# A change to a kernel

A Trainium2 kernel in raw Bass. Each change is traced through the code before it is run; then its result is given, and at the end why.

## The inputs

From the reference program:

~~~python
kernel_name = 'mk_flamingo_gated_d1_seqx_r4_1fc376'
~~~

The reference program's inputs, by name, type and shape:

~~~text
x: float32 [16, 128, 1024]
ctx_4096: float32 [16, 128, 1024]
mask_1x1xSxS2_ff0: float32 [1, 1, 128, 128]
g_xattn: float32 [1]
g_ffn: float32 [1]
L0_xattn_q_proj_w: float32 [4096, 1024]
L0_xattn_k_proj_w: float32 [1024, 1024]
L0_xattn_v_proj_w: float32 [1024, 1024]
L0_xattn_o_proj_w: float32 [1024, 4096]
L0_xattn_q_norm_w: float32 [128]
L0_xattn_k_norm_w: float32 [128]
L0_ffn_A: float32 [64, 16, 1024]
L0_ffn_B: float32 [64, 1024, 16]
L0_ffn_Wr: float32 [64, 1024]
~~~

## The kernel

This version passes the check below. Parts that the changes do not touch are left out, as marked.

~~~python
import concourse.bass as bass
from concourse import mybir
from contextlib import ExitStack
FP32 = mybir.dt.float32
FP32R = mybir.dt.float32r
ALU = mybir.AluOpType
ACT = mybir.ActivationFunctionType
AX = mybir.AxisListType
P = 128
S = 128
BATCHES = 16
HIDDEN = 1024
KT = HIDDEN // P
# ... lines 14 to 16 left out
TB = 4
BLOCKS = BATCHES // TB
TOK = TB * S
# ... lines 20 to 30 left out
def split_product(nc, out, pairs, first, last):
    done = None
    for i, (w_hi, w_lo, m_hi, m_lo) in enumerate(pairs):
        s, e = first and i == 0, last and i == len(pairs) - 1
# ... lines 35 to 38 left out
class Arena:
    def __init__(self, nc, tag):
        self.nc, self.tag, self.at = nc, tag, -(-nc.sbuf_base // 64) * 64
    def put(self, name, shape, dtype=FP32, over=None):
# ... lines 43 to 45 left out
        at = self.at if over is None else over
        t = self.nc.alloc_sbuf_tensor_at(f"{self.tag}_{name}", shape, dtype, offset=at)
        if over is None:
# ... lines 49 to 55 left out
def attention_phase(nc, ctx, sem, psum, d):
    a = Arena(nc, "at")
    ring = [a.pair(f"ring{s}", [P, UNIT], raw=True) for s in range(RING)]
    cx_hi, cx_lo, cx_raw = a.pair("ctx", [P, KT, TOK], raw=True)
    xn_hi, xn_lo = a.pair("xn", [P, KT, TOK])
    x_rows = a.put("x_rows", [P, TB, HIDDEN])
# ... lines 62 to 80 left out
    stats = a.put("stats", [P, TB, 2, 6])
    mv = a.put("mean_var", [P, TB, 2])
    x_ln, x_seed, x_v, x_t, x_rstd = (a.put("x_" + k, [P, TB]) for k in ("ln", "seed", "v", "t", "rstd"))
    k_ss, k_ln, k_seed, k_v, k_t, k_rstd = (a.put("k_" + k, [P, TB]) for k in ("ss", "ln", "seed", "v", "t", "rstd"))
    q_ss, q_ln, q_seed, q_v, q_t, q_rstd = (a.put("q_" + k, [P, TB]) for k in ("ss", "ln", "seed", "v", "t", "rstd"))
    nmax = a.put("neg_max", [P, TB])
    rsum = a.put("row_sum", [P, TB])
    rinv = a.put("row_inv", [P, TB])
    assert a.at <= nc.sbuf_top, a.at
    bank_a, bank_b, bank_o0, bank_o1, bank_s, bank_t, bank_x, bank_v = psum
    proj = (bank_a, bank_b)
# ... lines 92 to 97 stand in the diff
    row_stats, row_aggr, row_ln, row_seed, row_step, row_norm = (
        sem(k) for k in ("row_stats", "row_aggr", "row_ln", "row_seed", "row_step", "row_norm"))
    xt_done, xn_hi_done, xn_lo_done = sem("xt_done"), sem("xn_hi_done"), sem("xn_lo_done")
    kv_done, q_done, t1_done, s_done, pt_done = sem("kv_done"), sem("q_done"), sem("t1_done"), sem("s_done"), sem("pt_done")
    pv_done, o_done, kt_done = sem("pv_done"), sem("o_done"), sem("kt_done")
    k_squared, v_hi_done, k_copied, v_lo_done, k_seeded, kt_copied = (
        sem("k_squared"), sem("v_hi_done"), sem("k_copied"), sem("v_lo_done"), sem("k_seeded"), sem("kt_copied"))
    q_copied, q_squared, q_seeded = sem("q_copied"), sem("q_squared"), sem("q_seeded")
    rstd_step, k_scaled, v_moved = sem("rstd_step"), sem("k_scaled"), sem("v_moved")
    s_masked, s_max, p_exp, p_inv, p_norm = sem("s_masked"), sem("s_max"), sem("p_exp"), sem("p_inv"), sem("p_norm")
    pt_hi_done, pt_lo_done, ot_hi_done, ot_lo_done, acc_add = (
        sem("pt_hi_done"), sem("pt_lo_done"), sem("ot_hi_done"), sem("ot_lo_done"), sem("acc_add"))
    act_step = sem("act_step")
    vector_waited, pool_waited = sem("vector_waited"), sem("pool_waited")
    CONSTS = 5
# ... lines 113 to 115 left out
        return n * 25 + 5 * (item + 1)
    SPLIT_FIRST = {0: 3, 1: 4, 2: 5, 7: 6, 8: 7, 9: 8}
    SPLIT_LATER = {i: i + 3 + FIRST_UNITS - UPG for i in range(10)}
    xt_banks = (bank_v, bank_t, bank_o0, bank_o1)
    def ctx_part(t, half, i):
        return t[:, 2 * i:2 * i + 2, half * 2 * S:(half + 1) * 2 * S]
    @block.sync
    def _(sp):
        def unit(slot, src):
            sp.dma_start(ring[slot][2][:, :], src).then_inc(unit_raw[slot], 16)
        def load_ctx(b):
# ... lines 127 to 132 stand in the diff
        def x_in(b, i):
            sp.wait_ge(x2t_out, b * 64 + 16 * (i + 1))
            sp.dma_start(acc[:, 2 * i:2 * i + 2, :], d.x_t[b + 1, :, 2 * i:2 * i + 2, :]).then_inc(acc_raw, 16)
        def group(b, g, o_of, first=False, second=False, last=False):
            n = b * GROUPS + g
            sp.wait_ge(q_done, n * 4 - 1)
            unit(1, d.w_kv[g, 0])
            unit(2, d.w_kv[g, 1])
            if second:
                x_in(b - 1, 1)
                x2_out(b - 1, 2)
# ... lines 144 to 155 left out
            sp.wait_ge(q_done, n * 4 + 1)
            unit(3, d.w_o[o_of, 2])
            if last:
                load_ctx(b + 1)
            sp.wait_ge(o_done, n * 8 - 6)
            unit(4, d.w_q[g, 3])
            if first:
                x2_out(b - 1, 0)
            sp.wait_ge(q_done, n * 4 + 2)
            unit(0, d.w_o[o_of, 3])
            if first:
# ... lines 167 to 180 stand in the diff
        for i in range(4):
            sp.dma_start(acc[:, 2 * i:2 * i + 2, :], d.x_t[0, :, 2 * i:2 * i + 2, :]).then_inc(acc_raw, 16)
        sp.wait_ge(kv_done, 2)
        unit(0, d.w_q[0, 3])
        group(0, 1, 0)
        with sp.Fori(0, BLOCKS - 1) as b:
            sp.wait_ge(xt_done, b * KT + KT)
            sp.dma_start(x_rows[:, :, :], d.x_rows[b + 1]).then_inc(rows_raw, 16)
            with sp.Fori(2, GROUPS - 1) as g:
                group(b, g, g - 1)
            group(b, GROUPS - 1, GROUPS - 2, last=True)
            group(b + 1, 0, GROUPS - 1, first=True)
# ... lines 193 to 197 left out
        sp.wait_ge(q_done, n * 4 - 1)
        unit(1, d.w_o[GROUPS - 1, 0])
        unit(2, d.w_o[GROUPS - 1, 1])
        sp.wait_ge(q_done, n * 4)
        unit(3, d.w_o[GROUPS - 1, 2])
        unit(4, d.w_o[GROUPS - 1, 3])
        for i in range(4):
            x2_out(b, i)
        sp.wait_ge(x2t_out, BLOCKS * 64)
    @block.tensor
    def _(pe):
# ... lines 209 to 221 stand in the diff
                                         kt == 0, kt == KT - 1)
            done.then_inc(kv_done, 1)
        def query(j, w, xn_before=None):
            for kt in range(KT):
                if xn_before is not None:
                    pe.wait_ge(xn_lo_done, xn_before + (kt + 1))
                cols = slice(kt * P, kt * P + P)
                done = split_product(nc, proj[j % 2][:, :], [(w[0][:, cols], w[1][:, cols], xn_hi[:, kt, :], xn_lo[:, kt, :])],
                                     kt == 0, kt == KT - 1)
            done.then_inc(q_done, 1)
        def query_rows(n, j):
            pe.wait_ge(q_copied, n * 4 + (j + 1))
            if j:
                pe.wait_ge(q_squared, n * 4 + j)
# ... lines 236 to 258 left out
        def weighted_values(n, xn_before=None):
            pe.wait_ge(pt_lo_done, n * 4 + 4)
            for t, bank in enumerate((bank_v, bank_t, bank_o0, bank_o1)):
                if xn_before is not None:
# ... lines 263 to 265 left out
                if t == 2:
                    pe.wait_ge(acc_add, n * 8 + 8)
                done = split_product(nc, bank[:, :], [(
# ... lines 269 to 272 left out
        def output(n, c, w):
            bank = (bank_o0, bank_o1)[c % 2]
            if c < 2:
                pe.wait_ge(ot_lo_done, n * 4 + 4)
            else:
                pe.wait_ge(acc_add, n * 8 + (c + 7))
            pairs = []
            for h in range(GH):
                cols = slice((c % 2) * 512 + h * P, (c % 2) * 512 + h * P + P)
                pairs.append((w[0][:, cols], w[1][:, cols],
                              ot_hi[:, h, :, :].rearrange("p t q -> p (t q)"), ot_lo[:, h, :, :].rearrange("p t q -> p (t q)")))
            split_product(nc, bank[:, :], pairs, True, True).then_inc(o_done, 1)
        def group(b, g, first=False, only=False):
            n = b * GROUPS + g
            c = 0 if only else FIRST_UNITS - UPG
# ... lines 288 to 306 stand in the diff
                k = c + 2 + (j if only else 2 * j)
                if j == 1:
                    pe.wait_ge(v_lo_done, n * 2 + 2)
                query(j, w_ready(b, g, k), new_xn if j == 0 else None)
                if not only:
                    w = w_ready(b, g, k + 1)
                    output(n - 1, 2 * j, w)
                query_rows(n, j)
                if j == 0:
                    key_columns(n)
                if not only and j < 3:
                    output(n - 1, 2 * j + 1, w)
                if j:
                    probs_columns(n, j - 1)
                scores(n, j)
            if not only:
# ... lines 323 to 339 stand in the diff
                group(b, g)
            group(b + 1, 0, first=True)
        with pe.Fori(1, GROUPS) as g:
            group(BLOCKS - 1, g)
        n = BLOCKS * GROUPS - 1
        probs_columns(n, 3)
        weighted_values(n)
        for c in range(8):
            if c % 2 == 0:
                w = w_ready(BLOCKS - 1, GROUPS, c // 2 - 4)
            output(n, c, w)
    @block.scalar
    def _(act):
        def split(b, g, c):
            act.wait_ge(unit_raw[c % RING], b * (16 * UPB // RING) + g * (16 * UPG // RING) + 16 * (c // RING + 1))
            nc.scalar.copy(ring[c % RING][0][:, :], ring[c % RING][2][:, :]).then_inc(unit_hi, 1)
        def values_half(n, half):
            act.wait_ge(kv_done, n * 2 + (half + 1))
            bank = proj[half][:, :].rearrange("p (t c) -> p t c", c=256)
            for i in range(2):
                last = nc.scalar.activation(k_sq[:, 2 * half + i, :], bank[:, i, 0:128], ACT.Square,
                                            accum_out=k_ss[:, 2 * half + i:2 * half + i + 1])
            last.then_inc(k_squared, 1)
            nc.scalar.copy(vn_hi[:, 2 * half:2 * half + 2, :], bank[:, :, 128:256]).then_inc(v_hi_done, 1)
# ... lines 364 to 366 left out
        def heads_high(n):
            for t, bank in enumerate((bank_v, bank_t, bank_o0, bank_o1)):
                act.wait_ge(pv_done, n * 4 + (t + 1))
                nc.scalar.copy(ot_hi[:, :, t, :], bank[:, :].rearrange("p (h q) -> p h q", q=S)).then_inc(ot_hi_done, 1)
        def query_copied(n, j):
            act.wait_ge(q_done, n * 4 + (j + 1))
            nc.scalar.copy(qt[j % 2][:, :, :], proj[j % 2][:, :].rearrange("p (t q) -> p t q", q=S)).then_inc(q_copied, 1)
        def query_squares(n, j):
            act.wait_ge(t1_done, n * 4 + (j + 1))
            for t in range(TB):
                last = nc.scalar.activation(bank_t[:, t * S:t * S + S], bank_t[:, t * S:t * S + S], ACT.Square, accum_out=q_ss[:, t:t + 1])
            last.then_inc(q_squared, 1)
            act.wait_ge(q_squared, n * 4 + (j + 1))
# ... lines 380 to 388 stand in the diff
            nc.scalar.activation(x_ln[:, :], mv[:, :, 1], ACT.Ln, bias=eps[:, :]).then_inc(row_ln, 1)
            act.wait_ge(row_ln, b + 1)
            nc.scalar.activation(x_seed[:, :], x_ln[:, :], ACT.Exp, scale=-0.5).then_inc(row_seed, 1)
        def columns_high(b, kts):
            for kt in kts:
                act.wait_ge(xt_done, b * KT + (kt + 1))
                nc.scalar.copy(xn_hi[:, kt, :], xt_banks[kt % 4][:, :]).then_inc(xn_hi_done, 1)
        def exps(n, j):
            act.wait_ge(s_max, n * 4 + (j + 1))
            for t in range(TB):
                last = nc.scalar.activation(pr[:, t, :], sm[:, t, :], ACT.Exp, bias=nmax[:, t:t + 1], accum_out=rsum[:, t:t + 1])
            last.then_inc(p_exp, 1)
        def group(b, g, first=False, only=False, last=False):
            n = b * GROUPS + g
            where = SPLIT_FIRST if only else SPLIT_LATER
            def split_at(place):
# ... lines 405 to 419 stand in the diff
            nc.scalar.activation(k_ln[:, :], k_ss[:, :], ACT.Ln, bias=eps[:, :], scale=1.0 / HEAD_DIM).then_inc(act_step, 1)
            act.wait_ge(act_step, n * 5 + 1)
# ... lines 422 to 430 stand in the diff
            query_squares(n, 0)
            act.wait_ge(kt_done, n + 1)
            nc.scalar.activation(kt_sb[:, :, :], bank_x[:, :].rearrange("p (t q) -> p t q", q=S), ACT.Copy,
                                 scale=kw[:, :]).then_inc(kt_copied, 1)
            split_at(3)
            exps(n, 0)
            for j in (1, 2, 3):
                query_copied(n, j)
                split_at(2 * j + 2)
                query_squares(n, j)
                probs_high(n, j - 1)
                split_at(2 * j + 3)
                exps(n, j)
# ... lines 444 to 452 stand in the diff
        row_seeds(0)
        split(0, 0, 2)
        group(0, 0, first=True, only=True)
        with act.Fori(0, BLOCKS - 1) as b:
            with act.Fori(1, GROUPS - 1) as g:
                group(b, g)
            group(b, GROUPS - 1, last=True)
            group(b + 1, 0, first=True)
        with act.Fori(1, GROUPS) as g:
            group(BLOCKS - 1, g)
# ... lines 463 to 467 left out
    def _(dve):
        def split(b, g, c):
            hi, lo, raw = ring[c % RING]
            dve.wait_ge(unit_hi, b * UPB + g * UPG + (c + 1))
            nc.vector.tensor_tensor(lo[:, :], raw[:, :], hi[:, :].bitcast(FP32), ALU.subtract).then_inc(unit_lo, 1)
        def low(out, whole, hi):
            return nc.vector.tensor_tensor(out, whole, hi.bitcast(FP32), ALU.subtract)
        def alone():
            dve.sem_inc(vector_waited, 1)
        def values_half(n, half):
            bank = proj[half][:, :].rearrange("p (t c) -> p t c", c=256)
            dve.wait_ge(v_hi_done, n * 2 + (half + 1))
            nc.vector.tensor_copy(k_sb[:, 2 * half:2 * half + 2, :], bank[:, :, 0:128]).then_inc(k_copied, 1)
            low(vn_lo[:, 2 * half:2 * half + 2, :], bank[:, :, 128:256],
                vn_hi[:, 2 * half:2 * half + 2, :]).then_inc(v_lo_done, 1)
# ... lines 483 to 485 left out
        def heads_low(n):
            for t, bank in enumerate((bank_v, bank_t, bank_o0, bank_o1)):
                dve.wait_ge(ot_hi_done, n * 4 + (t + 1))
                low(ot_lo[:, :, t, :], bank[:, :].rearrange("p (h q) -> p h q", q=S), ot_hi[:, :, t, :]).then_inc(ot_lo_done, 1)
        def add_output(n, c):
            dve.wait_ge(o_done, n * 8 + (c + 1))
            nc.vector.scalar_tensor_tensor(acc[:, c, :], (bank_o0, bank_o1)[c % 2][:, :], tgx[:, :], acc[:, c, :],
                                           ALU.mult, ALU.add).then_inc(acc_add, 1)
        def softmax_max(n, j):
            dve.wait_ge(s_done, n * 4 + (j + 1))
            dve.wait_ge(rstd_step, newton_after(n, QUERIES + j))
            for t in range(TB):
                last = nc.vector.scalar_tensor_tensor(sm[:, t, :], bank_s[:, t * S:t * S + S], q_rstd[:, t:t + 1], mask[:, :],
                                                      ALU.mult, ALU.add)
            last.then_inc(s_masked, 1)
            dve.wait_ge(s_masked, n * 4 + (j + 1))
            nc.vector.tensor_reduce(nmax[:, :], sm[:, :, :], AX.X, ALU.max, negate=True).then_inc(s_max, 1)
        def softmax_norm(n, j):
            dve.wait_ge(p_exp, n * 4 + (j + 1))
            nc.vector.reciprocal(rinv[:, :], rsum[:, :]).then_inc(p_inv, 1)
# ... lines 506 to 518 stand in the diff
            last.then_inc(row_stats, 1)
            dve.wait_ge(row_stats, b * TB + (t + 1))
            alone()
            nc.vector.bn_aggr(mv[:, t, :], stats[:, t, :, :].rearrange("p i s -> p (i s)")).then_inc(row_aggr, 1)
        def normalise_rows(b, t):
            dve.wait_ge(row_step, b * 5 + 5)
            nc.vector.tensor_scalar(x_rows[:, t, :], x_rows[:, t, :], mv[:, t, 0:1], x_rstd[:, t:t + 1],
                                    ALU.subtract, ALU.mult).then_inc(row_norm, 1)
        def columns_low(b, kts):
            for kt in kts:
                dve.wait_ge(xn_hi_done, b * KT + (kt + 1))
                low(xn_lo[:, kt, :], xt_banks[kt % 4][:, :], xn_hi[:, kt, :]).then_inc(xn_lo_done, 1)
        def group(b, g, first=False, only=False, last=False):
            n = b * GROUPS + g
            where = SPLIT_FIRST if only else SPLIT_LATER
            def split_at(place):
                if place in where:
                    split(b, g, where[place])
            if last:
# ... lines 538 to 560 stand in the diff
                dve.wait_ge(acc_raw, b * 64 + 64 if not first else b * 64)
                add_output(n - 1, 0)
                add_output(n - 1, 1)
            softmax_max(n, 0)
            split_at(3)
            softmax_norm(n, 0)
            for j in (1, 2, 3):
                if not only:
                    add_output(n - 1, 2 * j)
                    if j < 3:
                        add_output(n - 1, 2 * j + 1)
                split_at(2 * j + 2)
                probs_low(n, j - 1)
                softmax_max(n, j)
                split_at(2 * j + 3)
                softmax_norm(n, j)
                if last and j < 3:
                    normalise_rows(b + 1, 2 * j - 2)
                    context_low(b + 1, j - 1)
                    normalise_rows(b + 1, 2 * j - 1)
# ... lines 581 to 591 stand in the diff
        dve.wait_ge(gate_tanh, 1)
        nc.vector.tensor_copy(rinv[:, 0:1], tgx[:, :]).then_inc(acc_add, 8)
        for t in range(TB):
            normalise_rows(0, t)
        split(0, 0, 2)
        group(0, 0, first=True, only=True)
        with dve.Fori(0, BLOCKS - 1) as b:
            with dve.Fori(1, GROUPS - 1) as g:
                group(b, g)
            group(b, GROUPS - 1, last=True)
            group(b + 1, 0, first=True)
# ... lines 603 to 608 left out
        for c in range(8):
            add_output(n, c)
    @block.gpsimd
    def _(pool):
        def alone():
            pool.sem_inc(pool_waited, 1)
        def newton(ss, scale, seed, v, t, out, step, after):
# ... lines 616 to 620 left out
            alone()
# ... lines 622 to 624 left out
        def rows(b):
            pool.wait_ge(row_seed, b + 1)
            alone()
            newton(mv[:, :, 1], 1.0, x_seed, x_v, x_t, x_rstd, row_step, b * 5 + 5)
        def group(b, g, last=False):
            n = b * GROUPS + g
            pool.wait_ge(k_seeded, n + 1)
            alone()
# ... lines 633 to 640 left out
            for j in range(GH):
                pool.wait_ge(q_seeded, n * 4 + (j + 1))
                alone()
                newton(q_ss[:, :], 1.0 / HEAD_DIM, q_seed, q_v, q_t, q_rstd, rstd_step, newton_after(n, QUERIES + j))
                if j == 0:
                    pool.wait_ge(v_lo_done, n * 2 + 2)
                    alone()
# ... lines 648 to 658 left out
def ffn_phase(nc, ctx, sem, psum, d):
# ... lines 660 to 675 left out
    g_rep = [a.put(f"gates_of_ranks{i}", [P, TOK]) for i in range(2)]
# ... lines 677 to 682 left out
    bank_h, bank_e, bank_x = psum[0:4], psum[4:6], psum[6:8]
    prep_banks = (bank_x[0], bank_x[1], bank_e[0], bank_e[1])
    const_in, x2_ln_in, x2_res_in, y_out = sem("f_const_in"), sem("x2_ln_in"), sem("x2_res_in"), sem("y_out")
    unit_raw = [sem(f"f_unit_raw{s}") for s in range(FFN_RING)]
    gate_tanh, gate_set, gates_zero = sem("f_gate_tanh"), sem("f_gate_set"), sem("gates_zero")
    unit_hi, unit_lo, router_hi, router_lo = sem("f_unit_hi"), sem("f_unit_lo"), sem("router_hi"), sem("router_lo")
    tt_done, row_stats, row_aggr, row_ln, row_seed, row_norm, rstd_step = (
        sem(k) for k in ("tt_done", "f_row_stats", "f_row_aggr", "row_ln", "f_row_seed", "f_row_norm", "f_rstd_step"))
    xt_done, xn_hi_done, xn_lo_done = sem("f_xt_done"), sem("f_xn_hi_done"), sem("f_xn_lo_done")
    r_done, sct_copied, st_done, gate_step, gate_max, gate_exp, gates_done = (
        sem(k) for k in ("r_done", "sct_copied", "st_done", "gate_step", "gate_max", "gate_exp", "gates_done"))
    gt_done, gt_hi_done, gt_lo_done = sem("gt_done"), sem("gt_hi_done"), sem("gt_lo_done")
    h_done, e_done, g_copied, hg_done, hg_hi_done, hg_lo_done = (
        sem(k) for k in ("h_done", "e_done", "g_copied", "hg_done", "hg_hi_done", "hg_lo_done"))
    y_done, y_add = sem("y_done"), sem("y_add")
    vector_waited, pool_waited = sem("f_vector_waited"), sem("f_pool_waited")
    CONSTS = 5
# ... lines 700 to 703 left out
    def _(sp):
        def unit(k, src):
            sp.dma_start(ring[k % FFN_RING][2][:, :], src).then_inc(unit_raw[k % FFN_RING], 16)
        def do_block(b, last):
            for c in range(FFN_RING, KT):
                sp.wait_ge(h_done, b * KT + (c - 3))
# ... lines 710 to 713 left out
            for c in range(FFN_RING):
                sp.wait_ge(h_done, b * KT + (c + 5))
                unit(c, d.w_b[c])
            for c in range(KT):
# ... lines 718 to 720 left out
                elif not last:
# ... lines 722 to 728 left out
        sp.dma_start(g_in[:, :], d.g_f).then_inc(const_in, 16)
        sp.dma_start(ident[:, :], d.ident).then_inc(const_in, 16)
        sp.dma_start(eps[:, :], d.eps).then_inc(const_in, 16)
        sp.dma_start(expand_in[:, :, :], d.expand).then_inc(const_in, 16)
        sp.dma_start(wr_raw[:, :, :], d.w_r.rearrange("p (k o) -> p k o", k=KT)).then_inc(const_in, 16)
# ... lines 734 to 740 left out
    def _(pe):
        def token_rows(b, t):
# ... lines 743 to 745 left out
                pe.wait_ge(row_norm, b * TB + (t - 1))
            for kt in range(KT):
                bank = prep_banks[2 * (t % 2) + kt // 4]
                done = nc.tensor.transpose(bank[:, (kt % 4) * P:(kt % 4) * P + P], x2_ln[:, kt, t * S:t * S + S], ident[:, :])
            done.then_inc(tt_done, 1)
        def hidden_columns(b, kts):
            for kt in kts:
                if kt == 0:
                    pe.wait_ge(row_norm, b * TB + TB)
                if kt >= 4:
                    pe.wait_ge(xn_lo_done, b * KT + (kt - 3))
# ... lines 757 to 764 stand in the diff
                                     kt == 0, kt == KT - 1)
            done.then_inc(done_sem, 1)
# ... lines 767 to 779 stand in the diff
            if c >= 2:
                pe.wait_ge(g_copied, b * KT + (c - 1))
            nc.tensor.matmul(bank_e[c % 2][:, :], expand[:, c, :], gt_hi[:, :], start=True, stop=False)
            nc.tensor.matmul(bank_e[c % 2][:, :], expand[:, c, :], gt_lo[:, :], start=False, stop=True).then_inc(e_done, 1)
        def output(b, o):
            w = w_ready(b, KT + o)
            if o >= 2:
                pe.wait_ge(y_add, b * KT + (KT + o - 1))
            else:
                pe.wait_ge(hg_done, b * KT + (5 + o))
            for c in range(KT):
                if o == 0:
                    pe.wait_ge(hg_lo_done, b * KT + (c + 1))
                done = split_product(nc, bank_h[o % 2][:, :], [(w[0][:, c, :], w[1][:, c, :], hg_hi[:, c, :], hg_lo[:, c, :])],
                                     c == 0, c == KT - 1)
            done.then_inc(y_done, 1)
        def do_block(b, last):
            times_xn(bank_h[3], (wr_hi, wr_lo), r_done, b)
            ranks(b, 0)
            pe.wait_ge(sct_copied, b + 1)
            for t in range(TB):
                done = nc.tensor.transpose(bank_x[0][:, t * P:t * P + P], sct[:, t, :], ident[:, :])
            done.then_inc(st_done, 1)
            ranks(b, 1)
            ranks(b, 2)
            pe.wait_ge(gates_done, b + 1)
# ... lines 806 to 819 stand in the diff
                    output(b, o)
                return
# ... lines 822 to 836 stand in the diff
        hidden_columns(0, range(KT))
        pe.wait_ge(router_lo, 1)
        with pe.Fori(0, BLOCKS - 1) as b:
            do_block(b, last=False)
        do_block(BLOCKS - 1, last=True)
    @block.scalar
    def _(act):
        def split(b, k):
            act.wait_ge(unit_raw[k % FFN_RING], b * (16 * UNITS // FFN_RING) + 16 * (k // FFN_RING + 1))
            nc.scalar.copy(ring[k % FFN_RING][0][:, :], ring[k % FFN_RING][2][:, :]).then_inc(unit_hi, 1)
        def row_seeds(b, t):
# ... lines 848 to 851 left out
        def columns_high(b, kts):
            for kt in kts:
                act.wait_ge(xt_done, b * KT + (kt + 1))
                nc.scalar.copy(xn_hi[:, kt, :], prep_banks[kt % 4][:, :]).then_inc(xn_hi_done, 1)
# ... lines 856 to 861 left out
        def do_block(b, last):
            act.wait_ge(r_done, b + 1)
            nc.scalar.copy(sct[:, :, :], bank_h[3][:, :].rearrange("p (t q) -> p t q", q=S)).then_inc(sct_copied, 1)
# ... lines 865 to 877 left out
                if c < 5:
                    split(b, c + 4)
            split(b, 9)
            gated_high(b, 7)
            split(b, 10)
            split(b, 11)
            if last:
                for k in range(12, UNITS):
                    split(b, k)
                return
# ... lines 888 to 901 stand in the diff
        act.preload_act_table_set("natural_log_exp_and_others")
        for t in range(TB):
            row_seeds(0, t)
        nc.scalar.copy(wr_hi[:, :, :], wr_raw[:, :, :]).then_inc(router_hi, 1)
        nc.scalar.copy(expand[:, :, :], expand_in[:, :, :]).then_inc(router_hi, 1)
        split(0, 0)
        columns_high(0, range(KT))
        split(0, 1)
        with act.Fori(0, BLOCKS - 1) as b:
            do_block(b, last=False)
        do_block(BLOCKS - 1, last=True)
    @block.vector
    def _(dve):
        def low(out, whole, hi):
            return nc.vector.tensor_tensor(out, whole, hi.bitcast(FP32), ALU.subtract)
        def alone():
            dve.sem_inc(vector_waited, 1)
        def split(b, k):
            hi, lo, raw = ring[k % FFN_RING]
            dve.wait_ge(unit_hi, b * UNITS + (k + 1))
            low(lo[:, :], raw[:, :], hi[:, :]).then_inc(unit_lo, 1)
        def row_statistics(b, t):
            dve.wait_ge(tt_done, b * TB + (t + 1))
            for i in range(2):
                done = nc.vector.bn_stats(stats[:, t, i, :], prep_banks[2 * (t % 2) + i][:, :])
            done.then_inc(row_stats, 1)
            dve.wait_ge(row_stats, b * TB + (t + 1))
            alone()
            nc.vector.bn_aggr(mv[:, t, :], stats[:, t, :, :].rearrange("p i s -> p (i s)")).then_inc(row_aggr, 1)
# ... lines 931 to 936 left out
        def columns_low(b, kts):
            for kt in kts:
                dve.wait_ge(xn_hi_done, b * KT + (kt + 1))
                low(xn_lo[:, kt, :], prep_banks[kt % 4][:, :], xn_hi[:, kt, :]).then_inc(xn_lo_done, 1)
        def choose(b):
# ... lines 942 to 945 left out
            alone()
# ... lines 947 to 950 left out
            alone()
# ... lines 952 to 956 left out
            alone()
# ... lines 958 to 961 left out
            alone()
# ... lines 963 to 967 left out
        def gate_softmax(b):
            step = b * GATE_STEPS
            dve.wait_ge(gate_exp, b + 1)
            dve.wait_ge(gate_step, step + 6)
            nc.vector.tensor_tensor(w1[:, :, :], ex[:, :, :], sel[:, :, :], ALU.mult).then_inc(gate_step, 1)
            dve.wait_ge(gate_step, step + 7)
            nc.vector.tensor_reduce(g_sum[:, :], w1[:, :, :], AX.X, ALU.add).then_inc(gate_step, 1)
            dve.wait_ge(gate_step, step + 8)
            nc.vector.reciprocal(g_inv[:, :], g_sum[:, :]).then_inc(gate_set, 1)
            dve.wait_ge(gate_set, b + 2)
# ... lines 978 to 983 stand in the diff
            low(hg_lo[:, c, :], hg[c % 2][:, :], hg_hi[:, c, :]).then_inc(hg_lo_done, 1)
        def add_output(b, o):
            dve.wait_ge(y_done, b * KT + (o + 1))
            if o == 0:
                dve.wait_ge(x2_res_in, b * 16 + 16)
            nc.vector.scalar_tensor_tensor(x2_res[:, o, :], bank_h[o % 2][:, :], tg2[:, :], x2_res[:, o, :],
                                           ALU.mult, ALU.add).then_inc(y_add, 1)
        def do_block(b, last):
            split(b, 2)
            choose(b)
# ... lines 994 to 1006 left out
            add_output(b, 0)
            if last:
                for o in range(1, KT):
                    if o < 5:
                        split(b, 11 + o)
                    add_output(b, o)
                return
            row_statistics(b + 1, 0)
            row_statistics(b + 1, 1)
            normalise_rows(b + 1, 0)
# ... lines 1017 to 1038 stand in the diff
        dve.wait_ge(gate_set, 1)
        nc.vector.memset(gates[:, :, EXPERTS:], 0.0).then_inc(y_add, KT)
        row_statistics(0, 0)
        row_statistics(0, 1)
        normalise_rows(0, 0)
        normalise_rows(0, 1)
        row_statistics(0, 2)
        row_statistics(0, 3)
        normalise_rows(0, 2)
        normalise_rows(0, 3)
        dve.wait_ge(router_hi, 2)
        low(wr_lo[:, :, :], wr_raw[:, :, :], wr_hi[:, :, :]).then_inc(router_lo, 1)
        split(0, 0)
        columns_low(0, range(KT))
# ... lines 1053 to 1057 left out
    def _(pool):
        def alone():
            pool.sem_inc(pool_waited, 1)
        def newton(b, t):
# ... lines 1062 to 1064 left out
            alone()
# ... lines 1066 to 1070 left out
            alone()
# ... lines 1072 to 1077 left out
def build(nc, d):
    with ExitStack() as ctx:
        psum = [ctx.enter_context(nc.psum_tensor(f"bank{i}", [P, 512], FP32)) for i in range(8)]
# ... lines 1081 to 1083 left out
def lay_out(i):
# ... lines 1085 to 1098 left out
    out = {
        "x_rows": x.reshape(BLOCKS, TB, P, HIDDEN).transpose(0, 2, 1, 3),
        "x_t": columns(x), "ctx_t": columns(c),
# ... lines 1102 to 1113 left out
class Declared:
    def __init__(self, nc, arrays):
        def arg(name):
            return nc.dram_tensor(f"in_{name}", arrays[name].shape, FP32, kind="ExternalInput").ap()
        self.x_rows = arg("x_rows")
        self.x_t = arg("x_t")
        self.ctx_t = arg("ctx_t")
# ... lines 1121 to 1145 left out
~~~

## The check

Each version is built for the chip and then run in the instruction-level simulator with its race detector on. The run must end, and the outputs must be finite and agree with the reference within bounds. A version can fail by a data race, a semaphore race, a deadlock, NaN or inf, wrong values, a read of memory that it has not written, or a refusal by the build. The simulator fills memory that was never written with NaN and refuses most reads of bytes that still belong to an earlier tile.

## Change 1, to the kernel above

~~~diff
--- before.py
+++ after.py
@@ -92,6 +92,8 @@
     const_in = sem("const_in")
     unit_raw = [sem(f"unit_raw{s}") for s in range(RING)]
     ctx_raw = [sem(f"ctx_raw{half}") for half in range(2)]
+    first_ctx_raw = [sem(f"first_ctx_raw{i}") for i in range(8)]
+    first_rows_raw = [sem(f"first_rows_raw{t}") for t in range(TB)]
     rows_raw, acc_raw, x2t_out = sem("rows_raw"), sem("acc_raw"), sem("x2t_out")
     gate_tanh, eps_set, kw_set = sem("gate_tanh"), sem("eps_set"), sem("kw_set")
     unit_hi, unit_lo, ctx_hi, ctx_lo = sem("unit_hi"), sem("unit_lo"), sem("ctx_hi"), sem("ctx_lo")
@@ -127,6 +129,9 @@
             for half in range(2):
                 tok = slice(half * 2 * S, (half + 1) * 2 * S)
                 sp.dma_start(cx_raw[:, :, tok], d.ctx_t[b, :, :, tok]).then_inc(ctx_raw[half], 16)
+        def first_ctx(half, parts):
+            for i in parts:
+                sp.dma_start(ctx_part(cx_raw, half, i), ctx_part(d.ctx_t[0], half, i)).then_inc(first_ctx_raw[4 * half + i], 16)
         def x2_out(b, i):
             sp.wait_ge(acc_add, (b + 1) * (8 * GROUPS) + (2 * i + 2))
             sp.dma_start(d.x2t[b, :, 2 * i:2 * i + 2, :], acc[:, 2 * i:2 * i + 2, :]).then_inc(x2t_out, 16)
@@ -167,14 +172,17 @@
                 x_in(b - 1, 0)
                 x2_out(b - 1, 1)
         unit(0, d.w_kv[0, 0])
-        load_ctx(0)
+        first_ctx(0, range(0, 2))
         unit(1, d.w_kv[0, 1])
+        first_ctx(0, range(2, 4))
+        first_ctx(1, range(4))
         sp.dma_start(gx[:, :], d.g_x).then_inc(const_in, 16)
         sp.dma_start(nw[:, :], d.norm_w).then_inc(const_in, 16)
         sp.dma_start(ident[:, :], d.ident).then_inc(const_in, 16)
         sp.dma_start(mask[:, :], d.mask).then_inc(const_in, 16)
         sp.dma_start(eps[:, :], d.eps).then_inc(const_in, 16)
-        sp.dma_start(x_rows[:, :, :], d.x_rows[0]).then_inc(rows_raw, 16)
+        for t in range(TB):
+            sp.dma_start(x_rows[:, t, :], d.x_rows[0, :, t, :]).then_inc(first_rows_raw[t], 16)
         unit(2, d.w_q[0, 0])
         unit(3, d.w_q[0, 1])
         unit(4, d.w_q[0, 2])
@@ -209,13 +217,15 @@
         def w_ready(b, g, c):
             pe.wait_ge(unit_lo, b * UPB + g * UPG + (c + 1))
             return ring[c % RING]
-        def keys_values(n, half, units, ctx_before=None):
+        def keys_values(n, half, units, ctx_before=None, second_unit_later=False):
             for t in (2 * half, 2 * half + 1):
                 tok = slice(t * S, t * S + S)
                 out = proj[half][:, (t % 2) * 256:(t % 2) * 256 + 256]
                 for kt in range(KT):
                     if ctx_before is not None and t % 2 == 0 and kt % 2 == 0:
                         pe.wait_ge(ctx_lo, ctx_before + (half * 4 + kt // 2 + 1))
+                    if second_unit_later and t == 0 and kt == 4:
+                        units.append(w_ready(0, 0, 1))
                     w_hi, w_lo, _ = units[kt // 4]
                     cols = slice((kt % 4) * 256, (kt % 4) * 256 + 256)
                     done = split_product(nc, out, [(cx_hi[:, kt, tok], cx_lo[:, kt, tok], w_hi[:, cols], w_lo[:, cols])],
@@ -288,19 +298,19 @@
             new_ctx = b * KT if first else None
             new_xn = b * KT if first else None
             if first and not only:
-                rows_transposed(b, n, range(0, 4), only)
-            units = (w_ready(b, g, c), w_ready(b, g, c + 1))
-            keys_values(n, 0, units, new_ctx)
-            if only:
-                rows_transposed(b, n, range(0, 4), only)
-            else:
+                rows_transposed(b, n, range(0, 2), only)
+            units = [w_ready(b, g, c)]
+            if not only:
+                units.append(w_ready(b, g, c + 1))
+            keys_values(n, 0, units, new_ctx, only)
+            if not only:
                 probs_columns(n - 1, 3)
             if first and not only:
-                rows_transposed(b, n, range(4, 8), only)
+                rows_transposed(b, n, range(2, 6), only)
             keys_values(n, 1, units, new_ctx)
-            if only:
-                rows_transposed(b, n, range(4, 8), only)
-            else:
+            if first:
+                rows_transposed(b, n, range(0 if only else 6, 8), only)
+            if not only:
                 weighted_values(n - 1, new_xn)
             pe.wait_ge(v_lo_done, n * 2 + 1)
             for j in range(GH):
@@ -323,17 +333,19 @@
                 output(n - 1, 7, w)
         def rows_transposed(b, n, kts, only):
             for kt in kts:
+                if kt == 0 and only:
+                    pe.wait_ge(const_in, 16 * CONSTS)
                 if kt == 0:
                     pe.wait_ge(row_norm, b * TB + TB)
-                    if not only:
-                        pe.wait_ge(q_squared, n * 4)
-                        pe.wait_ge(acc_add, n * 8)
+                if not only and kt == 1:
+                    pe.wait_ge(q_squared, n * 4)
+                if not only and kt in (2, 3):
+                    pe.wait_ge(acc_add, n * 8 + (kt - 3))
                 if kt >= 4:
                     pe.wait_ge(xn_lo_done, b * KT + (kt - 3))
                 for t in range(TB):
                     done = nc.tensor.transpose(xt_banks[kt % 4][:, t * S:t * S + S], x_rows[:, t, kt * P:kt * P + P], ident[:, :])
                 done.then_inc(xt_done, 1)
-        pe.wait_ge(const_in, 16 * CONSTS)
         group(0, 0, first=True, only=True)
         with pe.Fori(0, BLOCKS - 1) as b:
             with pe.Fori(1, GROUPS) as g:
@@ -380,9 +392,12 @@
             nc.scalar.activation(q_ln[:, :], q_ss[:, :], ACT.Ln, bias=eps[:, :], scale=1.0 / HEAD_DIM).then_inc(act_step, 1)
             act.wait_ge(act_step, n * 5 + (j + 2))
             nc.scalar.activation(q_seed[:, :], q_ln[:, :], ACT.Exp, scale=-0.5).then_inc(q_seeded, 1)
-        def ctx_high(b, half):
-            act.wait_ge(ctx_raw[half], b * 16 + 16)
-            for i in range(4):
+        def ctx_high(b, half, parts=range(4), is_first=False):
+            if not is_first:
+                act.wait_ge(ctx_raw[half], b * 16)
+            for i in parts:
+                if is_first:
+                    act.wait_ge(first_ctx_raw[4 * half + i], 16)
                 nc.scalar.copy(ctx_part(cx_hi, half, i), ctx_part(cx_raw, half, i)).then_inc(ctx_hi, 1)
         def row_seeds(b):
             act.wait_ge(row_aggr, b * TB + TB)
@@ -405,15 +420,13 @@
                 if place in where:
                     split(b, g, where[place])
             if first and not only:
-                columns_high(b, range(0, 4))
+                columns_high(b, range(0, 2))
             split_at(0)
             values_half(n, 0)
-            if only:
-                columns_high(b, range(0, 4))
-            else:
+            if not only:
                 probs_high(n - 1, 3)
             if first and not only:
-                columns_high(b, range(4, 8))
+                columns_high(b, range(2, 6))
             split_at(1)
             values_half(n, 1)
             act.wait_ge(k_squared, n * 2 + 2)
@@ -422,9 +435,9 @@
             nc.scalar.activation(k_seed[:, :], k_ln[:, :], ACT.Exp, scale=-0.5).then_inc(k_seeded, 1)
             if last:
                 row_seeds(b + 1)
-            if only:
-                columns_high(b, range(4, 8))
-            else:
+            if first:
+                columns_high(b, range(0 if only else 6, 8))
+            if not only:
                 heads_high(n - 1)
             query_copied(n, 0)
             split_at(2)
@@ -444,9 +457,10 @@
                 if last and j < 3:
                     ctx_high(b + 1, j - 1)
         split(0, 0, 0)
-        ctx_high(0, 0)
+        ctx_high(0, 0, range(0, 2), True)
         split(0, 0, 1)
-        ctx_high(0, 1)
+        ctx_high(0, 0, range(2, 4), True)
+        ctx_high(0, 1, range(4), True)
         act.wait_ge(const_in, 16 * CONSTS)
         nc.scalar.activation(tgx[:, :], gx[:, :], ACT.Tanh).then_inc(gate_tanh, 1)
         act.preload_act_table_set("natural_log_exp_and_others")
@@ -506,13 +520,16 @@
             dve.wait_ge(p_inv, n * 4 + (j + 1))
             nc.vector.tensor_tensor(pr[:, :, :], pr[:, :, :], rinv[:, :].unsqueeze(2).to_broadcast([P, TB, S]),
                                     ALU.mult).then_inc(p_norm, 1)
-        def context_low(b, half):
-            for i in range(4):
+        def context_low(b, half, parts=range(4)):
+            for i in parts:
                 dve.wait_ge(ctx_hi, b * KT + (half * 4 + i + 1))
                 low(ctx_part(cx_lo, half, i), ctx_part(cx_raw, half, i), ctx_part(cx_hi, half, i)).then_inc(ctx_lo, 1)
-        def row_statistics(b, t):
-            if t == 0:
-                dve.wait_ge(rows_raw, b * 16 + 16)
+        def row_statistics(b, t, is_first=False):
+            if is_first:
+                dve.wait_ge(first_rows_raw[t], 16)
+                alone()
+            elif t == 0:
+                dve.wait_ge(rows_raw, b * 16)
                 alone()
             for i in range(2):
                 last = nc.vector.bn_stats(stats[:, t, i, :], x_rows[:, t, i * 512:i * 512 + 512])
@@ -538,23 +555,21 @@
                 row_statistics(b + 1, 0)
                 row_statistics(b + 1, 1)
             if first and not only:
-                columns_low(b, range(0, 4))
+                columns_low(b, range(0, 2))
             split_at(0)
             values_half(n, 0)
-            if only:
-                columns_low(b, range(0, 4))
-            else:
+            if not only:
                 probs_low(n - 1, 3)
             if first and not only:
-                columns_low(b, range(4, 8))
+                columns_low(b, range(2, 6))
             split_at(1)
             if last:
                 row_statistics(b + 1, 2)
                 row_statistics(b + 1, 3)
             values_half(n, 1)
-            if only:
-                columns_low(b, range(4, 8))
-            else:
+            if first:
+                columns_low(b, range(0 if only else 6, 8))
+            if not only:
                 heads_low(n - 1)
             split_at(2)
             if not only:
@@ -581,11 +596,12 @@
             if not only:
                 add_output(n - 1, 7)
         split(0, 0, 0)
-        context_low(0, 0)
+        context_low(0, 0, range(0, 2))
         split(0, 0, 1)
+        context_low(0, 0, range(2, 4))
         context_low(0, 1)
         for t in range(TB):
-            row_statistics(0, t)
+            row_statistics(0, t, True)
         dve.wait_ge(const_in, 16 * CONSTS)
         nc.vector.tensor_scalar(kw[:, :], nw[:, 0:1], nw[:, 1:2], float(HEAD_DIM) ** -0.5, ALU.mult, ALU.mult).then_inc(kw_set, 1)
         dve.wait_ge(kw_set, 1)
@@ -757,8 +773,10 @@
                 for t in range(TB):
                     done = nc.tensor.transpose(prep_banks[kt % 4][:, t * S:t * S + S], rows[:, t, kt * P:kt * P + P], ident[:, :])
                 done.then_inc(xt_done, 1)
-        def times_xn(bank, w, done_sem, b=None):
+        def times_xn(bank, w, done_sem, b=None, halfway=None):
             for kt in range(KT):
+                if halfway is not None and kt == KT // 2:
+                    halfway()
                 if b is not None:
                     pe.wait_ge(xn_lo_done, b * KT + (kt + 1))
                 done = split_product(nc, bank[:, :], [(w[0][:, kt, :], w[1][:, kt, :], xn_hi[:, kt, :], xn_lo[:, kt, :])],
@@ -767,13 +785,13 @@
         def w_ready(b, k):
             pe.wait_ge(unit_lo, b * UNITS + (k + 1))
             return [w[:, :].rearrange("p (k o) -> p k o", k=KT) for w in ring[k % FFN_RING][:2]]
-        def ranks(b, c):
+        def ranks(b, c, halfway=None):
             w = w_ready(b, c)
             if c < 2:
                 pe.wait_ge(y_add, b * KT + (KT - 1 + c))
             if c >= 4:
                 pe.wait_ge(hg_done, b * KT + (c - 3))
-            times_xn(bank_h[c % 4], w, h_done)
+            times_xn(bank_h[c % 4], w, h_done, halfway=halfway)
         def gates_of_ranks(b, c):
             if c == 0:
                 pe.wait_ge(gt_lo_done, b + 1)
@@ -806,14 +824,15 @@
             for t in range(TB):
                 done = nc.tensor.transpose(bank_x[1][:, t * S:t * S + S], gates[:, t, :], ident[:, :])
             done.then_inc(gt_done, 1)
-            ranks(b, 3)
-            gates_of_ranks(b, 0)
-            gates_of_ranks(b, 1)
+            def first_gates():
+                gates_of_ranks(b, 0)
+                gates_of_ranks(b, 1)
+            ranks(b, 3, first_gates)
             for c in range(4, KT):
                 ranks(b, c)
-                gates_of_ranks(b, c - 2)
-            gates_of_ranks(b, 6)
-            gates_of_ranks(b, 7)
+                if c < KT - 1:
+                    gates_of_ranks(b, 2 * c - 6)
+                    gates_of_ranks(b, 2 * c - 5)
             output(b, 0)
             if last:
                 for o in range(1, KT):
@@ -822,15 +841,16 @@
             token_rows(b + 1, 0)
             token_rows(b + 1, 1)
             output(b, 1)
+            output(b, 2)
             token_rows(b + 1, 2)
-            output(b, 2)
             token_rows(b + 1, 3)
             output(b, 3)
+            output(b, 4)
             hidden_columns(b + 1, range(0, 4))
-            output(b, 4)
+            output(b, 5)
             hidden_columns(b + 1, range(4, 8))
-            for o in range(5, KT):
-                output(b, o)
+            output(b, 6)
+            output(b, 7)
         pe.wait_ge(const_in, 16 * CONSTS)
         for t in range(TB):
             token_rows(0, t)
@@ -888,14 +908,14 @@
             row_seeds(b + 1, 0)
             row_seeds(b + 1, 1)
             split(b, 12)
+            split(b, 13)
             row_seeds(b + 1, 2)
-            split(b, 13)
             row_seeds(b + 1, 3)
             split(b, 14)
+            split(b, 15)
             columns_high(b + 1, range(0, 4))
-            split(b, 15)
+            split(b, 16)
             columns_high(b + 1, range(4, 8))
-            split(b, 16)
             split(b, 17)
         act.wait_ge(const_in, 16 * CONSTS)
         nc.scalar.activation(tg[:, :], g_in[:, :], ACT.Tanh).then_inc(gate_tanh, 1)
@@ -978,6 +998,7 @@
             nc.vector.tensor_tensor(gates[:, :, 0:EXPERTS], w1[:, :, :], g_inv[:, :].unsqueeze(2).to_broadcast([P, TB, EXPERTS]),
                                     ALU.mult).then_inc(gates_done, 1)
         def gated(b, c):
+            dve.wait_ge(h_done, b * KT + (c + 1))
             dve.wait_ge(g_copied, b * KT + (c + 1))
             nc.vector.tensor_tensor(hg[c % 2][:, :], bank_h[c % 4][:, :], g_rep[c % 2][:, :], ALU.mult).then_inc(hg_done, 1)
             dve.wait_ge(hg_hi_done, b * KT + (c + 1))
@@ -1017,22 +1038,22 @@
             normalise_rows(b + 1, 1)
             add_output(b, 1)
             split(b, 12)
+            split(b, 13)
+            add_output(b, 2)
             row_statistics(b + 1, 2)
+            row_statistics(b + 1, 3)
             normalise_rows(b + 1, 2)
-            add_output(b, 2)
-            split(b, 13)
-            row_statistics(b + 1, 3)
             normalise_rows(b + 1, 3)
+            split(b, 14)
             add_output(b, 3)
-            split(b, 14)
+            split(b, 15)
+            add_output(b, 4)
             columns_low(b + 1, range(0, 4))
-            add_output(b, 4)
-            split(b, 15)
+            split(b, 16)
+            add_output(b, 5)
             columns_low(b + 1, range(4, 8))
-            add_output(b, 5)
-            split(b, 16)
+            split(b, 17)
             add_output(b, 6)
-            split(b, 17)
             add_output(b, 7)
         dve.wait_ge(gate_tanh, 1)
         nc.vector.tensor_scalar(tg2[:, :], tg[:, :], ALPHA_OVER_RANK, None, ALU.mult).then_inc(gate_set, 1)
~~~

### Trace

1. The hunks, in order.
   - Attention gets eight `first_ctx_raw` and four `first_rows_raw` semaphores.
   - SP loads block 0's context in eight parts and `x_rows` in four.
   - `keys_values` may fetch its second unit at `kt == 4`.
   - PE `group` reorders the row transposes, and `rows_transposed` splits its waits and takes over `const_in`.
   - ACT and DVE reorder `columns_high` and `columns_low`. `ctx_high`, `context_low` and `row_statistics` get first-block forms, with thresholds `b * 16` otherwise in `ctx_high` and `row_statistics`.
   - In the FFN, `gates_of_ranks` moves earlier and `gated` waits on `h_done`. The tails of PE, ACT and DVE are reordered around `output`, `split` and `add_output`.

2. New semaphores. Counting the printed lists gives about 72 names in attention and 45 in the FFN, against 256 in hardware. The index `4 * half + i` covers 0..7 once each, and every semaphore gets one DMA of 16, so no two DMAs share a count.

3. First loads. `first_ctx(0, 0..1)`, `(0, 2..3)` and `(1, 0..3)` cover `cx_raw` [128, 8, 512] with [128, 2, 256] parts. ACT waits on each part before its copy. DVE reads `cx_raw` after `ctx_hi` 1..8 in the same order (split 0, parts 0-1, split 1, parts 2-3, half 1). Both engines agree, so neither waits on a later step of the other. Rows: DVE waits `first_rows_raw[t]` before `bn_stats` of t.

4. Thresholds after block 0. Block 0 no longer increments `rows_raw` or `ctx_raw`. The loop at b=0 loads `d.x_rows[1]`, giving `rows_raw` 16, and `row_statistics(b + 1, 0)` waits 1*16. `load_ctx(1)` gives `ctx_raw[half]` 16, and `ctx_high(1, half)` waits 16. At b=2 both are 48 and both waits are 48. Does the reload of `x_rows` race with the four first DMAs? SP waits `xt_done` 8. PE had waited `row_norm` 4, and DVE had waited all four `first_rows_raw`. The chain is closed.

5. Second unit. With `only`, `units` holds unit 0. At t=0, kt=4 PE waits `ctx_lo` 3, then `unit_lo` 2, and appends. kt 0..3 index 0 and kt 4..7 index 1. Token 1 and half 1 find both entries. Without `only`, both are there beforehand.

6. `const_in` on PE. The first PE use of `ident` in the printed order is `rows_transposed` at kt=0 with `only`, which now waits 80 first. `keys_values` uses no constant. Later uses follow in PE order.

7. First group. PE runs kv half 0, half 1, then kt 0..7. ACT runs `values_half` 0 and 1, the k seeds, then columns 0..7. DVE runs `values_half` 0 and 1, then columns 0..7. PE at kt=4 waits `xn_lo_done` 1, and both engines reach column 0 without needing kt=4. Unit 5 needs `kv_done` 2, which is earlier. No cycle.

8. Later first groups (n = b*GROUPS): which tenant does each bank still hold?
   - kt=0 takes `bank_v` with only the `row_norm` wait. Its last tenant in the printed lines is `weighted_values(n-2)`, and PE passed `ot_lo_done` in `output(n-2, 0)` during group n-1.
   - kt=1 takes `bank_t` after `q_squared` n*4, the last square of group n-1.
   - kt=2 takes `bank_o0`, last read by `add_output(n-2, 6)`. With the initial 8 that count is 8+(n-2)*8+7 = n*8-1, exactly `n * 8 + (kt - 3)`.
   - kt=3 gives n*8, the count of c=7.

9. Could `probs_columns(n-1, 3)`, now between kt 1 and kt 2, share one of these banks? Its body is left out. The old order put it between kt 3 and kt 4, and kt 4 entered `bank_v` on `xn_lo_done` 1 alone, which suggests another bank.

10. Order of the consumers: columns 0-1, `values_half` 0, probs 3, columns 2-5, `values_half` 1, columns 6-7, on both ACT and DVE. PE: kt 0-1, kv 0, probs, kt 2-5, kv 1, kt 6-7. kt=5 waits `xn_lo_done` 2, done before probs; kt=6 waits 3, from columns 2-5. Each wait points backwards. The last tenants of the four banks before `weighted_values` are still kt 4..7.

11. FFN gates. PE now runs ranks 3 (first half), gates 0 and 1, the rest of ranks 3, ranks 4, gates 2-3, ranks 5, gates 4-5, ranks 6, gates 6-7, ranks 7. `2 * c - 6` and `2 * c - 5` at c = 4, 5, 6 give 2..7, all once. The interleaved matmuls write `bank_e`, while ranks 3 accumulates in `bank_h[3]`. The zero region is per bank, so the open sum survives.

12. Lost implication: `g_copied` used to imply `h_done`, because gates c followed ranks c. Gates 7 now precedes ranks 7, and gates 0 needs no more than ranks 0-2 plus half of 3. The line `dve.wait_ge(h_done, b * KT + (c + 1))` restores the order for `bank_h[c % 4]`.

13. Cycle check. Gates 7 waits `g_copied` 6. Copy 5 needs `e_done` 6 and at most `hg_done` 5, hence ranks 0..4. Unit 8 needs `h_done` 5. Ranks 7 waits `hg_done` 4. All are behind PE's position.

14. `g_rep[c % 2]` reuse. The old PE order put gates k, for k up to 5, behind `hg_done` k-1; gates 3 now follows only ranks 4, which waited `hg_done` 1. ACT's copy 3 must know that `gated` 1 finished. The copy body is left out. The printed `gated_high(b, 7)` after the loop shows the high copies trailing by one, which would give `hg_done` c-1 before copy c. This stays slightly open.

15. FFN tail. DVE: add 1, splits 12 and 13, add 2, statistics 2-3, norms 2-3, split 14, add 3, split 15, add 4, columns, split 16, add 5, columns, split 17, add 6, add 7. Unit 12+k reuses the slot read by output k. Split 13 needs output 1; split 14 output 2; split 15 output 3; split 16 output 4; split 17 output 5. Output o waits add o-2, always ahead of that split. Output 4 needs unit 12, output 5 unit 13, output 7 unit 15, all split earlier. ACT holds the same split order.

16. `token_rows` 2 and 3 wait norms 0 and 1, done before add 1. Statistics 2 and 3 follow add 2, and PE reaches both tokens after output 2, which needs add 0. `hidden_columns` 0..3 waits all norms; kt 4..7 waits `xn_lo_done` 1..4 from columns before split 16. No cycle. `bank_e` under token 1 is free because output 0 waited `hg_lo_done` 8.

17. Weighing. No printed wait fails and no cycle appears. The riskiest new access is `gated` reading `bank_h` with gates issued ahead of ranks, closed by the added `h_done` wait. Next come the split bank waits of `rows_transposed`, closed by `n * 8 + (kt - 3)`. What remains is the hidden `g_rep` copy and the hidden probs bank; a miss there would be a data race. The forecast is a pass.

Verdict before the run: it passes the check (chance of passing: 86 in 100).

### Result

The version passed the check.

## Why change 1 passed

A near version failed with a data race:

~~~text
PsumBankConflict: PSUM bank conflict (core 0): DVE READ(bank3) and the earlier PE WRITE(bank3) both use PSUM bank 3, partitions 0-31, and nothing orders them: the earlier instruction is PE instruction #11696 and engine DVE is only synchronized with PE instructions through #11672.
Prior Instruction I-5682 :  PE Matmult out=[dt.float32@bank3_set:[[512, 128], [1, 512]]] in=[dt.float32r@ff_xn_hi_5059_set+3584:[[4096, 128], [1, 512]], dt.float32r@ff_ring3_lo_5051_set+896:[[1024, 128], [1, 128]]] start_tensor_calc=False stop_tensor_calc=True tile_size=(128, 128) tile_position=(0, 0)  update:S[h_done]++1
[cut]
~~~

From that version to this one:

~~~diff
--- before.py
+++ after.py
@@ -999,4 +999,5 @@
                                     ALU.mult).then_inc(gates_done, 1)
         def gated(b, c):
+            dve.wait_ge(h_done, b * KT + (c + 1))
             dve.wait_ge(g_copied, b * KT + (c + 1))
             nc.vector.tensor_tensor(hg[c % 2][:, :], bank_h[c % 4][:, :], g_rep[c % 2][:, :], ALU.mult).then_inc(hg_done, 1)
~~~

The easiest place to break is the FFN's early gate matmuls. With `gates_of_ranks(b, 2 * c - 6)` and `2 * c - 5`, gates 6 and 7 are issued at c = 6, before `ranks(b, 7)`. `g_copied` for gate 7 can therefore arrive while PE is still writing `bank_h[3]`. Gates 0 to 6 each still follow their own ranks, so only c = 7 lost the order that `g_copied` used to imply.

The passing version restores it with `dve.wait_ge(h_done, b * KT + (c + 1))`; for c = 7 that is the eighth `h_done` of the block, incremented by the last matmul of `ranks(b, 7)`.

The near version lacks only this line. Its message names a DVE read of bank 3 against a PE write that updates `h_done`, from `ff_ring3_lo` at +896, the last 128 columns. The DVE access is likely `gated(b, 7)`. DVE knew PE only through #11672, 24 instructions before #11696. That gap would fit eight `kt` steps of three matmuls after gate 7, but the body of `split_product` is partly left out.

The deciding rule is in the message: both engines use bank 3, partitions 0-31, and nothing orders them. The Trainium skill's PSUM page agrees that two engines in one bank and quadrant collide.

On a chip. No chip run of this version is shown, and a pass in the simulator leaves that open.

The trace in hindsight. The forecast was right. Step 12 decided it: it names the lost implication, picks gates 7 ahead of ranks 7, and quotes the wait that closes it. Step 14 rested on left-out lines: gates 3 follows ranks 4 and its `hg_done` 1, and the `g_rep` copy that must know `gated` 1 has finished is not printed. Step 13's bound of `hg_done` 5 rests on the same hidden copy. Step 9 inferred the bank of `probs_columns` from the old order. The pass settles these doubts for the simulator's check, with no race or hang reported; it does not show which hidden wait does the work.

To carry over. When PE work is issued ahead of a matmul it used to follow, check each consumer that learned of that matmul only through the moved work's semaphore. Run the last index by hand, since here only c = 7 lost its order.
